# A change to a kernel

A Trainium2 kernel in raw Bass. Each change is traced through the code before it is run; then its result is given, and at the end why.

## The inputs

From the reference program:

~~~python
kernel_name = 'mk_early_fusion_embed_d1_tok_img256_r4_73974f'
~~~

The reference program's inputs, by name, type and shape:

~~~text
x: float32 [64, 64, 64, 3]
x_txt: int32 [64, 77]
L0_tok_fc0_w: float32 [3, 32]
L0_tok_fc0_b: float32 [32]
L0_tok_ln0_g: float32 [32]
L0_tok_ln0_b: float32 [32]
L0_tok_w1r: float32 [4, 32, 32, 12, 12]
L0_tok_w1i: float32 [4, 32, 32, 12, 12]
L0_tok_w2r: float32 [4, 32, 32, 12, 12]
L0_tok_w2i: float32 [4, 32, 32, 12, 12]
L0_tok_conv_w: float32 [4, 32, 32]
L0_tok_conv_b: float32 [4, 32]
L0_tok_ln_g: float32 [4, 32]
L0_tok_ln_b: float32 [4, 32]
L0_tok_fc1_w: float32 [32, 128]
L0_tok_fc1_b: float32 [128]
L0_tok_fc2_w: float32 [128, 64]
L0_tok_fc2_b: float32 [64]
L0_tok_fc3_w: float32 [64, 1]
L0_tok_fc3_b: float32 [1]
L0_txt_token_emb: float32 [8000, 64]
L0_txt_instr_emb: float32 [1024, 64]
L0_txt_arg_emb: float32 [1024, 64]
L0_txt_gamma: float32 [64]
L0_txt_beta: float32 [64]
L0_attn_W_qkv: float32 [192, 64]
L0_attn_W_proj: float32 [64, 64]
L0_attn_b_proj: float32 [64]
L0_attn_temperature: float32 [1]
L0_ffn_route_id: int32 [64]
L0_ffn_Wi: float32 [128, 64]
L0_ffn_bi: float32 [128]
L0_ffn_Wr: float32 [2, 16, 128, 128]
L0_ffn_br: float32 [2, 16, 128]
L0_ffn_Ws: float32 [2, 1, 128, 128]
L0_ffn_bs: float32 [2, 1, 128]
L0_ffn_Wo: float32 [64, 128]
L0_ffn_bo: float32 [64]
~~~

## The kernel

This version passes the check below. Parts that the changes do not touch are left out, as marked.

~~~python
import numpy as np
import concourse.bass as bass
from concourse import mybir
from contextlib import ExitStack, nullcontext
F32 = mybir.dt.float32
I32 = mybir.dt.int32
ALU = mybir.AluOpType
ACT = mybir.ActivationFunctionType
AX = mybir.AxisListType
IMGS, Y, X, C = 64, 64, 64, 32
PAIRS = IMGS // 2
KX, KYH = 12, 12
KY = 2 * KYH
MODES = KYH * KX
LAYERS = 4
CH = C // 2
STEM = 0
COUPLES = PAIRS // 2
TRIG = 2 * KX
EPS = 1e-5
TXT = 77
TOK = Y + TXT
TH = (TXT + 1) // 2
GATHERS = 8
WCH = MODES // COUPLES
ROWBUFS = 6
def at_least(eng, sem, value):
    if isinstance(value, int) and value <= 0:
        return
    eng.wait_ge(sem, value)
def waits_apart(eng, passed):
    eng.sem_inc(passed, 1)
def couple(step, i, per, pairs=2):
    for p in range(pairs):
        for j in range(per):
            step(i, p, j)
def each_step(eng, step, drain, per):
    couple(step, 0, per)
    couple(step, 1, per)
    with eng.Fori(2, COUPLES - 1) as i:
        couple(step, i, per)
    couple(step, COUPLES - 1, per)
    couple(step, COUPLES, per, drain)
def behind(i, p, j, lag, per):
    n, j = divmod(per * p + j - lag, per)
    i, p = i + n // 2, n % 2
    if isinstance(i, int) and not 0 <= i < COUPLES:
        return None
    return i, p, j
def token_network(nc, t, tokens):
    with ExitStack() as ctx:
        def sb(name, shape, dt=F32):
            return ctx.enter_context(nc.sbuf_tensor(name, shape, dt))
        def sem(name):
            return ctx.enter_context(nc.semaphore(name))
        h_dram = nc.dram_tensor("h_scratch", [PAIRS, 128, 16 * 128], F32).ap()
        g_dram = nc.dram_tensor("g_scratch", [KY, 2, IMGS, 2, 6 * CH * 2], F32).ap()
        wsb = sb("wsb", [128, MODES, 2, C])
        xsb = sb("xsb", [128, MODES, IMGS])
        hc = [sb(f"hc{p}", [128, 16, 128]) for p in range(2)]
        ho = [sb(f"ho{h}", [128, 8, 128]) for h in range(2)]
        hp = [sb(f"hp{p}", [128, 2, C, 2, 16]) for p in range(2)]
        zb = [sb(f"zb{p}", [128, 2, 512]) for p in range(2)]
        gin = sb("gin", [128, 4, 2, KX // 2, CH])
        gt = [sb(f"gt{p}", [128, CH, 4, 2, KX // 2]) for p in range(2)]
        asb = [sb(f"asb{p}", [128, 2 * KX, C, 2]) for p in range(2)]
        sq = [sb(f"sq{u}", [128, C + 1, 16]) for u in range(2)]
        sql = [sb(f"sql{u}", [128, 2, C + 1, 8]) for u in range(2)]
        zt = [sb(f"zt{h}", [128, 2, 512]) for h in range(2)]
        var = [sb(f"var{u}", [128, 16]) for u in range(2)]
        rstd = [sb(f"rstd{u}", [128, 16]) for u in range(2)]
        mhalf = sb("mhalf", [128, 16])
        sums, root, inv, step = ([sb(f"{n}{h}", [128, 2, 16]) for h in range(2)] for n in ("sums", "root", "inv", "step"))
        wmean = sb("wmean", [128, WCH, 2])
        gs = [flat[:, 768 * n:768 * n + 768].rearrange("p (g b s a c) -> p g b s a c", g=2, b=2, s=2, c=CH)
              for flat in (*(tile[:].rearrange("p u c v r -> p (u c v r)") for tile in hp), asb[1][:].rearrange("p x c s -> p (x c s)"))
              for n in range(2)]
# ... lines 78 to 83 stand in the diff
        cy = sb("cy", [128, KY])
        gbx = sb("gbx", [128, LAYERS, 2, C])
        dyi = sb("dyi", [128, 2, 32])
        ex = sb("ex", [128, 128])
        sgn = sb("sgn", [128, 1])
        side = sb("side", [128, 1])
        cw = sb("cw", [128, LAYERS, 2 * C])
        cwm = sb("cwm", [128, LAYERS, 2])
        cwl = sb("cwl", [128, 2 * C])
        cb = sb("cb", [64, LAYERS, C])
        cbm = sb("cbm", [64, LAYERS])
        f0 = sb("f0", [128, C, 16])
        f0m = sb("f0m", [128, 16])
        lnp = sb("lnp", [128, 2])
        stem_gb = sb("stem_gb", [128, 4])
        fc1 = sb("fc1", [128, 128])
        fc1b = sb("fc1b", [128, 1])
        fc2 = sb("fc2", [128, 64])
        fc2b = sb("fc2b", [128, 1])
        fc3 = sb("fc3", [128, 32])
        fc3b = sb("fc3b", [128, 1])
        state = sb("state", [128, TXT], I32)
        idx = sb("idx", [128, 3, TH], I32)
        emb = sb("emb", [128, TH, 64])
        txt_gb = sb("txt_gb", [128, 2, 64])
        tstat = sb("tstat", [128, TH])
        tmhalf = sb("tmhalf", [128, TH])
        PAD = 64
        add = [a1[:, b, 0:PAD + TXT] for b in range(2)]
        top = [a2[0][:, b, 0:PAD + TXT] for b in range(2)]
        pos, args = a1[:, 0, 256:256 + TXT], a2[0][:, 0, 256:256 + TXT]
        more = sb("more", [128, TH - 25, 64])
        by_row = lambda flat: flat.rearrange("p (a n) -> p a n", n=64)
        a2_rows = [by_row(tile[:].rearrange("p u n -> p (u n)")) for tile in a2]
        rows1 = [(slice(0, C), by_row(a1[:].rearrange("p y n -> p (y n)"))), (slice(C, TH), a2_rows[0][:, 0:TH - C])]
        rows2 = [(slice(0, 9), a2_rows[0][:, 7:16]), (slice(9, 25), a2_rows[1]), (slice(25, TH), more[:])]
        ps = ctx.enter_context(nc.psum_tensor("ps", [128, 8, 512], F32))
        def is_last(s):
            return isinstance(s, int) and s == LAYERS
        def main_ps(s, h, u):
            return ps[:, u if is_last(s) else 2 * h + u, :]
        t_mid, t_last = ps[:, 4, :], ps[:, 2, :]
        z_mid, z_last = [ps[:, 5 + c, :] for c in range(2)], [ps[:, 6 + c, 0:128] for c in range(2)]
        x_ps = ps[:, 6, 0:2 * MODES]
        a_ps = ps[:, 7, 0:8 * TRIG * 2]
        f1_ps, f2_ps, f3_ps = ps[:, 4:8, :], ps[:, 4:6, :], ps[:, 3, :]
        const_in = sem("const_in")
        late_in = sem("late_in")
        xin_ones = sem("xin_ones")
        small_step = sem("small_step")
        passed = sem("passed")
        zeroed = sem("zeroed")
        consts_ready = sem("consts_ready")
        xin_in = [sem(f"xin_in{p}") for p in range(2)]
        w_in = sem("w_in")
        w_mean = sem("w_mean")
        w_sub = sem("w_sub")
        w_cent = sem("w_cent")
        cw_ready = sem("cw_ready")
        main_ready = sem("main_ready")
        sq_ready = sem("sq_ready")
        var_ready = sem("var_ready")
        root_ready = sem("root_ready")
        newton = sem("newton")
        dc_ready = sem("dc_ready")
        rstd_ready = sem("rstd_ready")
        norm_ready = sem("norm_ready")
        gain_ready = sem("gain_ready")
        zt_ready = sem("zt_ready")
# ... lines 153 to 174 left out
        a2_ready = sem("a2_ready")
        f3_psr = sem("f3_psr")
# ... lines 177 to 188 left out
        late_loads = [(dyi, t["dyi"]), (ex, t["ex"]), (sgn, t["sgn"]), (side, t["side"]), (fc1, t["fc1_w"]), (fc1b, t["fc1_b"]),
                      (fc2, t["fc2_w"]), (fc2b, t["fc2_b"]), (fc3, t["fc3_w"]), (fc3b, t["fc3_b"])]
# ... lines 191 to 196 left out
        def where(i, p, h, lag):
            c = behind(i, p, h, lag, 2)
            return c and (2 * c[0] + c[1], c[2])
        def stored(eng, s, e):
            at_least(eng, g_out[e % ROWBUFS], 32 * (KY // 2 // ROWBUFS * (s - 1) + e // ROWBUFS))
# ... lines 202 to 227 left out
        def _(sp):
# ... lines 229 to 257 left out
            def stem_step(i, p, h):
                g = 2 * i + p
                if behind(i, p, h, 0, 2):
                    if p == 0 and h == 0:
                        load_w(0, i)
                    if h == 1 and (nxt := behind(i, p, 0, -4, 2)):
# ... lines 264 to 266 left out
                if c := where(i, p, h, 2):
# ... lines 268 to 286 left out
            def layer_pass(s):
                between(s, False)
                def step(i, p, h):
                    g = 2 * i + p
                    if p == 0 and h == 0 and behind(i, p, h, 0, 2):
                        load_w(s, i)
                    if nxt := where(i, p, h, -2):
# ... lines 294 to 296 left out
                    if h == 1 and behind(i, p, h, 0, 2) and (nxt := where(i, p, 0, -4)):
# ... lines 298 to 300 left out
                    if h == 0:
                        for lag in (3, 2):
                            if c := where(i, p, h, lag):
                                store_h(s, *c)
                each_step(sp, step, 2, 2)
            def last_pass(s):
                between(s, True)
                def step(i, p, h):
                    g = 2 * i + p
                    if behind(i, p, h, 0, 2) and (nxt := where(i, p, h, -4)):
# ... lines 311 to 317 left out
                    if h == 0 and (c := behind(i, p, 1, 4, 2)):
# ... lines 319 to 321 left out
                        for m in range(2):
                            for k in range(2):
                                for u in range(2):
                                    row = 32 * (2 * k + u)
                                    sp.dma_start(
                                        tokens[bass.ds(2 * n + m, 1)].rearrange("a y x -> (a y) x")[0:Y]
                                        .rearrange("(e k u v) x -> k u v e x", k=2, u=2, v=2)[k, u],
                                        hst[c[1]][row:row + 2].rearrange("v (e m x) -> v m e x", m=2, x=64)[:, m]
# ... lines 330 to 342 left out
        def _(pe):
            pe.wait_ge(const_in, NCONST)
            pe.wait_ge(consts_ready, CONSTS)
            def widen_stem(p, i, h):
                q = 2 * (2 * i + p) + h
                at_least(pe, norm_ready, 2 * q - 2)
# ... lines 349 to 403 left out
            def i1_last(b, g, h, e):
                if h == 0 and e == 0:
                    pe.wait_ge(gt_ready, rank(LAYERS, g) - PAIRS + 1)
                if isinstance(g, int):
                    at_least(pe, zl_ready, 8 * g + 4 * h + 2 * e)
# ... lines 409 to 412 left out
            def turn(s, b, g, h, k):
# ... lines 414 to 418 left out
                at_least(pe, hc_ready, n + k)
# ... lines 420 to 431 left out
            def f1(s, b, g, j):
# ... lines 433 to 436 left out
                at_least(pe, a_ready, 4 * rank(s, g) + j)
                for k in range(8):
                    for a in range(2):
                        for u in range(2):
                            row = 64 * a + 32 * u
                            last = nc.tensor.matmul(a_ps[row:row + 32, 2 * TRIG * k:2 * TRIG * k + 2 * TRIG],
                                                    hp[b][:, u, 8 * j + k].rearrange("p v r -> p (v r)"),
                                                    d1[:, a].rearrange("p x s -> p (x s)"),
                                                    start=True, stop=True, tile_position=(0, row))
                last.then_inc(a_psr, 1)
            def f2(s, b, g, m):
                if m == 0:
                    pe.wait_ge(a_ready, 4 * rank(s, g) + 4)
                    at_least(pe, x_ready, rank(s, g))
# ... lines 451 to 458 left out
            def stem():
                def step(i, p, h):
                    old, t = behind(i, p, h, 3, 2), behind(i, p, h, 2, 2)
                    if behind(i, p, h, 0, 2):
# ... lines 463 to 469 left out
                    if c := behind(i, p, h, 5, 2):
# ... lines 471 to 494 left out
                    if old:
                        turn(s, 0, g - 1, 0, 0)
                    if older:
                        with where_older(g):
                            f2(s, 0, g - 2, 1)
                    if old:
                        turn(s, 0, g - 1, 0, 1)
                    if here:
                        widen(s, 0, g, 1)
                        conv(s, 0, g, 1)
                    for j, piece in enumerate(((0, 6), (6, 11), (11, 16), None)):
                        if old:
                            f1(s, 0, g - 1, j)
                        if here and piece:
                            with where_next(g):
                                i1(s, g + 1, *piece)
                step(0)
                with pe.Fori(1, PAIRS) as g:
                    step(g)
                step(PAIRS)
                step(PAIRS + 1)
            def mix(s):
                before = KY // 2 * (s - 1)
                pe.wait_ge(x_ready, PAIRS * s)
                pe.wait_ge(w_cent, COUPLES * s)
                pe.wait_ge(hc_ready, 4 * PAIRS * s)
                waits_apart(pe, passed)
                for e in range(KY // 2):
                    if e >= 4:
                        for b in range(2):
                            pe.wait_ge(gs_ready[b], before + e - 3)
                        waits_apart(pe, passed)
                    for a in range(6):
                        for j in range(2):
                            for b in range(2):
                                k, mode = slice(64 * b, 64 * b + 64), KY * a + 2 * e + j
                                last = nc.tensor.matmul(
                                    ps[64 * j:64 * j + 64, 2 * (e % 4) + b, 64 * a:64 * a + 64],
                                    xsb[k, mode, :], wsb[k, mode].rearrange("k s c -> k (s c)"),
                                    start=True, stop=True, tile_position=(64 * b, 64 * j))
                    last.then_inc(mix_ready, 1)
                for b in range(2):
                    pe.wait_ge(gs_ready[b], KY // 2 * s)
                waits_apart(pe, passed)
            def fc1_rows(g, h, k):
                n = 4 * g + 2 * h + k
                pe.wait_ge(hc_ready, 4 * PAIRS * LAYERS + n + 1)
                at_least(pe, a2_ready, n)
                pe.wait_ge(zl_ready, batches_before(g, h, k))
                for y in range(4):
                    rows = slice(32 * y, 32 * y + 32)
                    last = nc.tensor.matmul(f1_ps[:, y, :], fc1[rows],
                                            ho[h][rows, 4 * k:4 * k + 4, :].rearrange("c a n -> c (a n)"),
                                            start=True, stop=True, tile_position=(32 * y, 0))
                last.then_inc(f1_psr, 1)
            def batches_before(g, h, k):
                n = 8 * g + 4 * h + 2 * k + 16
                return min(n, 8 * PAIRS) if isinstance(n, int) else n
            def fc2_rows(g, h, k):
                n = 4 * g + 2 * h + k
                for u in range(2):
                    pe.wait_ge(a1_ready, 2 * n + u + 1)
                    for v in range(2):
                        last = nc.tensor.matmul(f2_ps[64 * v:64 * v + 64, u, :], fc2[:], a1[:, 2 * u + v, :],
                                                start=True, stop=True, tile_position=(0, 64 * v))
                last.then_inc(f2_psr, 1)
            def fc3_rows(g, h):
                pe.wait_ge(a2_ready, 4 * g + 2 * h + 2)
                at_least(pe, hst_ready, 2 * g + h)
# ... lines 564 to 570 stand in the diff
                return 8 * (g - b) + 16 + 16 * (LAYERS - 1) * PAIRS * (1 - b)
            def last_pass(s):
                def step(i, p, h):
                    g = 2 * i + p
                    heads, c, nxt = where(i, p, h, 2), where(i, p, h, 1), where(i, p, h, -2)
# ... lines 576 to 586 stand in the diff
                            i1_last(1 - p, *nxt, k)
                        if c:
                            turn_last(*c, k)
                each_step(pe, step, 2, 2)
            stem()
            pe.wait_ge(late_in, NLATE)
            pe.wait_ge(dc_ready, 1)
            mix(1)
            with pe.Fori(1, LAYERS) as s:
                i1(s, 0, 0, 16)
                layer(s)
                mix(s + 1)
            for h in range(2):
                for e in range(2):
                    i1_last(0, 0, h, e)
            pe.wait_ge(zl_ready, 8)
            last_pass(LAYERS)
        @block.scalar
        def _(act):
            act.wait_ge(const_in, NCONST)
            act.wait_ge(consts_ready, CONSTS)
            def square(s, g, h, u):
                q = 2 * rank(s, g) + h
                act.wait_ge(main_ready, q + 1)
                at_least(act, var_ready, 2 * q + u - 1)
                if is_last(s):
                    dst = sql[u][:, :, 0:C, :].rearrange("p v c r -> p v (c r)")
                else:
                    dst = sq[u][:, 0:C, :].rearrange("p (v c) n -> p v (c n)", v=2)
                nc.scalar.activation(dst, main_ps(s, h, u).rearrange("p (v n) -> p v n", v=2), ACT.Square
                                     ).then_inc(sq_ready, 1)
            def gelu(s, g, h, u):
                if u == 0 and h == 0:
                    act.wait_ge(a_psr, 4 * rank(s, g))
                if u == 0 and h == 1:
                    act.wait_ge(t_ready, 4 * rank(s, g))
                act.wait_ge(zt_ready, 4 * (rank(s, g) - PAIRS) + 2 * h + u + 1)
                nc.scalar.activation(hp_unit(0, h, u), zt[h][:, u].rearrange("p (n r) -> p n r", r=8), ACT.Gelu
                                     ).then_inc(hp_ready, 1)
            def hc_copy(s, g, h, k):
                if k == 0:
                    at_least(act, h_out[h], 16 * rank(s, g))
                act.wait_ge(t_ready, 4 * rank(s, g) + 2 * h + k + 1)
                dst = ho[h][:, 4 * k:4 * k + 4].rearrange("p a n -> p (a n)")
                if s is STEM:
                    nc.scalar.activation(dst, t_mid, ACT.Identity, bias=stem_gb[:, 1:2], scale=stem_gb[:, 0:1]).then_inc(hc_ready, 1)
                else:
                    nc.scalar.copy(dst, t_mid).then_inc(hc_ready, 1)
            def stem_root(g, h):
                act.wait_ge(var_ready, 4 * g + 2 * h + 2)
                nc.scalar.activation(root[h][:], sums[h][:], ACT.Sqrt).then_inc(root_ready, 1)
            def affine(g, h, k):
                act.wait_ge(t_ready, 4 * rank(LAYERS, g) + 2 * h + k + 1)
                nc.scalar.activation(ho[h][:, 4 * k:4 * k + 4].rearrange("p a n -> p (a n)"), t_last, ACT.Identity,
                                     bias=lnp[:, 1:2], scale=lnp[:, 0:1]).then_inc(hc_ready, 1)
            def a_copy(s, b, g, j):
                act.wait_ge(a_psr, 4 * rank(s, g) + j + 1)
                nc.scalar.copy(asb[b][:, :, 8 * j:8 * j + 8, :].rearrange("p x g s -> p g x s"),
                               a_ps.rearrange("p (g x s) -> p g x s", g=8, s=2)).then_inc(a_ready, 1)
            def z_copy(s, g):
                act.wait_ge(z_psr, rank(s, g) - PAIRS + 1)
                nc.scalar.copy(z_part(zb[0], CH, CH), z_mid[1][0:64 + 2 * TRIG].rearrange("k (c e n) -> k c e n", c=CH, e=2)
                               ).then_inc(zb_ready[1], 1)
            def x_copy(s, g):
                act.wait_ge(x_psr, rank(s, g) + 1)
                dst, src = xsb[:, :, bass.ds(2 * g, 2)], x_ps.rearrange("p (m k) -> p k m", m=2)
                if s is STEM:
                    nc.scalar.activation(dst, src, ACT.Copy, scale=stem_gb[:, 2:3]).then_inc(x_ready, 1)
                else:
                    nc.scalar.copy(dst, src).then_inc(x_ready, 1)
            def coefficients(s, g, n):
                if n == 0:
                    act.wait_ge(gt_in[0], 96 * (rank(s, g) - PAIRS + 1))
                dst, src = gt[0][:, :, :, n, :], gin[:, :, n].rearrange("k m a c -> k c m a")
                if n == 0:
                    nc.scalar.copy(dst, src)
                else:
                    nc.scalar.activation(dst, src, ACT.Copy, scale=side[:]).then_inc(gt_ready, 1)
            def stem():
                def step(i, p, h):
                    g, t, old = 2 * i + p, where(i, p, h, 2), behind(i, p, h, 3, 2)
                    if behind(i, p, h, 0, 2):
                        square(STEM, g, h, 0)
                        square(STEM, g, h, 1)
                    if old:
                        a_copy(STEM, old[1], 2 * old[0] + old[1], 2 * old[2])
                    if t:
                        hc_copy(STEM, *t, 0)
                    if behind(i, p, h, 0, 2):
                        stem_root(g, h)
                    if old:
                        a_copy(STEM, old[1], 2 * old[0] + old[1], 2 * old[2] + 1)
                    if (c := where(i, p, h, 5)) and c[1] == 1:
                        x_copy(STEM, c[0])
                    if t:
                        hc_copy(STEM, *t, 1)
                each_step(act, step, 3, 2)
            def layer(s):
                def even(i, p):
                    here, old, older, nxt = (where(i, p, 0, lag) for lag in (0, 2, 4, -2))
                    if older:
                        hc_copy(s, older[0], 1, 0)
                    if here:
                        square(s, here[0], 0, 0)
                    if older:
                        hc_copy(s, older[0], 1, 1)
                    if here:
                        square(s, here[0], 0, 1)
                    if old:
                        gelu(s, old[0], 1, 0)
                        hc_copy(s, old[0], 0, 0)
                    if here and nxt:
                        coefficients(s, nxt[0], 0)
                    if old:
                        gelu(s, old[0], 1, 1)
                        hc_copy(s, old[0], 0, 1)
                    if older:
                        x_copy(s, older[0])
                    if here and nxt:
                        coefficients(s, nxt[0], 1)
                def odd(i, p):
                    here, old, nxt = (where(i, p, 0, lag) for lag in (0, 2, -2))
                    if here:
                        square(s, here[0], 1, 0)
                        square(s, here[0], 1, 1)
                    if old:
                        for j in range(4):
                            if j == 3 and nxt:
                                z_copy(s, nxt[0])
                            a_copy(s, 0, old[0], j)
                    elif nxt:
                        z_copy(s, nxt[0])
                    if here:
                        gelu(s, here[0], 0, 0)
                        gelu(s, here[0], 0, 1)
                each_step(act, lambda i, p, h: odd(i, p) if h else even(i, p), 2, 2)
            def mix(s):
                for e in range(KY // 2):
                    stored(act, s, e)
                    act.wait_ge(mix_ready, KY // 2 * (s - 1) + e + 1)
                    nc.scalar.copy(gs[e % ROWBUFS][:, :, 1], by_group(ps[:, 2 * (e % 4) + 1, 0:KX * C])).then_inc(gs_ready[1], 1)
                    if e > 0:
                        store_rows(act, s, e - 1, 1)
                store_rows(act, s, KY // 2 - 1, 1)
                all_stored(act, s)
                load_rows(act, 0, 0, 1)
            def conv_weights(s):
                act.wait_ge(main_ready, 2 * PAIRS * s)
                nc.scalar.copy(cwl[:], cw[:, bass.ds(s - 1, 1)].rearrange("p a n -> p (a n)")).then_inc(cw_ready, 1)
            def gelu1(g, h, k):
                act.wait_ge(f1_psr, 4 * g + 2 * h + k + 1)
                for u in range(2):
                    nc.scalar.activation(a1[:, 2 * u:2 * u + 2, :], f1_ps[:, 2 * u:2 * u + 2, :], ACT.Gelu, bias=fc1b[:]
# ... lines 740 to 754 stand in the diff
                            gelu2(*heads, k)
                        if c:
                            affine(*c, k)
                each_step(act, step, 2, 2)
            stem()
            act.sem_inc(hp_ready, 4 * PAIRS)
            act.wait_ge(late_in, NLATE)
            with act.Fori(1, LAYERS) as s:
                conv_weights(s)
                mix(s)
                for c in range(2):
                    coefficients(s, 0, c)
                z_copy(s, 0)
                layer(s)
            conv_weights(LAYERS)
            mix(LAYERS)
            for h in range(2):
                act.wait_ge(h_out[h], 16 * PAIRS * LAYERS)
            last_pass(LAYERS)
        @block.vector
        def _(dve):
            def text_rows():
                n = 0
                def link(*ins):
                    nonlocal n
                    for x in ins:
                        x.then_inc(scan, 1)
                    n += len(ins)
                    dve.wait_ge(scan, n)
                v = nc.vector
                link(*[v.memset(tile, 0.0) for tile in (*add, *top)], v.memset(idx[:], 0), v.memset(tmhalf[:], -0.5))
                dve.wait_ge(txt_in, 48)
                link(v.tensor_scalar(add[0][:, PAD + 1:], state[:, 0:TXT - 1], 5.0, None, ALU.is_equal))
                link(v.tensor_tensor(top[0][:, PAD:], add[0][:, PAD:], pos, ALU.mult))
                b = 0
                for d in (1, 2, 4, 8, 16, 32, 64):
                    link(v.tensor_tensor(add[1 - b][:, PAD:], add[b][:, PAD:], add[b][:, PAD - d:PAD - d + TXT], ALU.add),
                         v.tensor_tensor(top[1 - b][:, PAD:], top[b][:, PAD:], top[b][:, PAD - d:PAD - d + TXT], ALU.max))
                    b = 1 - b
                link(v.tensor_tensor(args, pos, top[b][:, PAD:], ALU.subtract))
                for half in range(2):
                    k, r, w = TH * half, slice(64 * half, 64 * half + 64), TH if half == 0 else TXT - TH
                    for m, src in enumerate((state[r, k:k + w], add[b][r, PAD + k:PAD + k + w], args[r, k:k + w])):
                        v.tensor_copy(idx[r, m, 0:w], src).then_inc(idx_ready, 1)
            def chained(n):
                def link(*ins):
                    nonlocal n
                    for x in ins:
                        x.then_inc(tnorm, 1)
                    n += len(ins)
                    dve.wait_ge(tnorm, n)
                return link
            def text_sum():
                v, wide, link = nc.vector, [128, TH, 64], chained(0)
                dve.wait_ge(gathered, 16 * 3 * TH)
                for rows in (rows1, rows2):
                    link(*[v.tensor_tensor(emb[:, piece], emb[:, piece], tile, ALU.add) for piece, tile in rows])
                link(v.tensor_reduce(tstat[:], emb[:], axis=AX.X, op=ALU.add))
                link(v.tensor_scalar(tstat[:], tstat[:], 1.0 / 64, None, ALU.mult))
                link(v.tensor_tensor(emb[:], emb[:], tstat[:].unsqueeze(2).to_broadcast(wide), ALU.subtract))
            def text_squares():
                v, link = nc.vector, chained(TNORM - 8)
                link(*[v.tensor_tensor(tile, emb[:, piece], emb[:, piece], ALU.mult) for piece, tile in rows1])
                link(*[v.tensor_reduce(tstat[:, piece], tile, axis=AX.X, op=ALU.add) for piece, tile in rows1])
                link(v.tensor_scalar(tstat[:], tstat[:], 1.0 / 64, EPS, ALU.mult, ALU.add))
            def text_end(n):
                v, wide = nc.vector, [128, TH, 64]
                if n == 0:
# ... lines 823 to 855 left out
            def reduce(s, g, h, u):
                n = 4 * rank(s, g) + 2 * h + u
                dve.wait_ge(sq_ready, n + 1)
                if s is STEM:
                    at_least(dve, root_ready, 2 * g + h - 1)
# ... lines 861 to 863 left out
                at_least(dve, rstd_ready, n - 1)
# ... lines 865 to 869 left out
            def normalise(s, g, h, u):
# ... lines 871 to 876 left out
                else:
                    at_least(dve, hp_ready, n - 3)
# ... lines 879 to 892 left out
            def stem_normalise(b, g, h, u):
                if u == 0:
                    dve.wait_ge(newton, 4 * (2 * g + h) + 4)
                    if h == 0:
                        at_least(dve, a_psr, 4 * (g - 1))
# ... lines 898 to 908 left out
            def bias(s, g, h, u):
# ... lines 910 to 917 left out
            def z_copy_last(b, g, h, e):
                dve.wait_ge(zl_psr, 4 * g + 2 * h + e + 1)
                for c in range(2):
                    nc.vector.tensor_copy(z_part_last(zb[b], CH * c + 8 * h + 4 * e, 4),
                                          z_last[c][0:64 + 2 * TRIG].rearrange("k (c n r) -> k c n r", c=4, r=8)
                                          ).then_inc(zl_ready, 1)
            def coefficients(b, g):
                dve.wait_ge(gt_in[b], 48 * (g - b) + 96 + 96 * (LAYERS - 1) * PAIRS * (1 - b))
                for n in range(2):
                    dst, src = gt[b][:, :, :, n, :], gin[:, :, n].rearrange("k m a c -> k c m a")
                    if n == 0:
                        nc.vector.tensor_copy(dst, src)
                    else:
                        nc.vector.tensor_scalar(dst, src, side[:], None, ALU.mult).then_inc(gt_ready, 1)
            def w_sum(s, i):
                dve.wait_ge(w_in, 16 * (COUPLES * s + i + 1))
                if not (isinstance(i, int) and i == 0 and s is STEM):
                    dve.wait_ge(w_cent, COUPLES * s + i)
                nc.vector.tensor_reduce(wmean[:], wsb[:, bass.ds(i * WCH, WCH)],
                                        axis=AX.X, op=ALU.add).then_inc(w_mean, 1)
            def stem():
                def step(i, p, h):
                    g, old = 2 * i + p, behind(i, p, h, 1, 2)
                    here = behind(i, p, h, 0, 2)
                    if old:
                        o = 2 * old[0] + old[1]
                        stem_scale(o, old[2])
                        for u in range(2):
                            stem_normalise(old[1], o, old[2], u)
                    if here:
                        for u in range(2):
                            reduce(STEM, g, h, u)
                    if p == 0 and h == 1 and here:
                        w_sum(STEM, i)
                for i in range(2):
                    couple(step, i, 2)
                text_rows()
                with dve.Fori(2, COUPLES) as i:
                    couple(step, i, 2)
                couple(step, COUPLES, 2, 3)
            def layer(s):
                def even(i, p):
                    here, old = where(i, p, 0, 0), where(i, p, 0, 1)
                    if old:
                        normalise(s, *old, 0)
                        gain(s, *old, 0)
                        bias(s, *old, 0)
                    if here:
                        reduce(s, *here, 0)
                    if old:
                        normalise(s, *old, 1)
                        gain(s, *old, 1)
                        bias(s, *old, 1)
                    if here:
                        reduce(s, *here, 1)
                def odd(i, p):
                    here, old = where(i, p, 1, 0), where(i, p, 1, 1)
                    if old:
                        normalise(s, *old, 0)
                        gain(s, *old, 0)
                        bias(s, *old, 0)
                    if here:
                        reduce(s, *here, 0)
                    if old:
                        normalise(s, *old, 1)
                    if here:
                        reduce(s, *here, 1)
                    if old:
                        gain(s, *old, 1)
                    if nxt := where(i, p, 0, -2):
                        z_copy(s, nxt[0])
                    if old:
                        bias(s, *old, 1)
                    if here and p == 0:
                        w_sum(s, i)
                each_step(dve, lambda i, p, h: odd(i, p) if h else even(i, p), 2, 2)
            def last_pass(s):
                def step(i, p, h):
# ... lines 996 to 1015 stand in the diff
                        text_end(2)
                each_step(dve, step, 2, 2)
            def out_copy(g, h, b):
                dve.wait_ge(f3_psr, 2 * g + h + 1)
                if h == 0:
                    at_least(dve, tok_out[b], 64 * (g - b))
                nc.vector.tensor_scalar(hst[b][:, 512 * h:512 * h + 512], f3_ps, fc3b[:], None, ALU.add).then_inc(hst_ready, 1)
            def mix(s):
                for e in range(KY // 2):
                    stored(dve, s, e)
                    dve.wait_ge(mix_ready, KY // 2 * (s - 1) + e + 1)
                    copy = nc.vector.tensor_copy(gs[e % ROWBUFS][:, :, 0], by_group(ps[:, 2 * (e % 4), 0:KX * C]))
                    if e == 0:
                        copy.then_inc(gs_part, 1)
                        dve.wait_ge(gs_part, s)
                        dc = gs[0][0:IMGS, :, 0, 0, 0, :]
                        copy = nc.vector.tensor_tensor(dc, dc, cb[:, bass.ds(s - 1, 1), :]
                                                       .rearrange("p a (g c) -> p (a g) c", g=2), ALU.add)
                    copy.then_inc(gs_ready[0], 1)
            stem()
            dve.wait_ge(x_ready, PAIRS)
            nc.vector.tensor_scalar(xsb[:, 0, :], xsb[:, 0, :], stem_gb[:, 3:4], None, ALU.add).then_inc(dc_ready, 1)
            dve.sem_inc(gain_ready, 4 * PAIRS)
            dve.wait_ge(late_in, NLATE)
            mix(1)
            text_sum()
            with dve.Fori(1, LAYERS) as s:
                z_copy(s, 0)
                layer(s)
                mix(s + 1)
            text_squares()
            coefficients(0, 0)
            for h in range(2):
                for e in range(2):
                    z_copy_last(0, 0, h, e)
            coefficients(1, 1)
            last_pass(LAYERS)
        @block.gpsimd
        def _(pool):
            nc.gpsimd.memset(gin[:], 0.0).then_inc(zeroed, 1)
            pool.wait_ge(const_in, NCONST)
            pool.wait_ge(consts_ready, CONSTS)
            def rstds(s, g, h, u):
                pool.wait_ge(var_ready, 4 * rank(s, g) + 2 * h + u + 1)
                nc.gpsimd.tensor_tensor(rstd[u][:], var[u][:], mhalf[:], ALU.pow).then_inc(rstd_ready, 1)
            def w_centre(s, i):
                k = COUPLES * s + i
                chunk = wsb[:, bass.ds(i * WCH, WCH)]
                if s is STEM and isinstance(i, int) and i == 0:
                    pool.wait_ge(late_in, NLATE)
                pool.wait_ge(w_mean, k + 1)
                waits_apart(pool, passed)
                nc.gpsimd.tensor_scalar(wmean[:], wmean[:], 1.0 / C, None, ALU.mult).then_inc(w_sub, 1)
                pool.wait_ge(w_sub, 2 * k + 1)
                nc.gpsimd.tensor_tensor(chunk, chunk, wmean[:].unsqueeze(3).to_broadcast([128, WCH, 2, C]),
                                        ALU.subtract).then_inc(w_sub, 1)
                pool.wait_ge(w_sub, 2 * k + 2)
                waits_apart(pool, passed)
                nc.gpsimd.tensor_tensor(chunk[:, :, 0, :], chunk[:, :, 0, :], sgn[:].unsqueeze(2).to_broadcast([128, WCH, C]),
                                        ALU.mult).then_inc(w_cent, 1)
            def run_pass(s, final=False):
                def step(i, p, h):
                    if behind(i, p, h, 0, 2):
                        for u in range(2):
                            rstds(s, 2 * i + p, h, u)
                        if p == 0 and h == 1 and not final:
                            w_centre(s, i)
                each_step(pool, step, 0, 2)
# ... lines 1084 to 1111 left out
def attention_and_experts(nc, t, tokens, out):
    with ExitStack() as ctx:
        def sb(name, shape, dt=F32):
            return ctx.enter_context(nc.sbuf_tensor(name, shape, dt))
# ... lines 1116 to 1164 left out
        ps = ctx.enter_context(nc.psum_tensor("pst", [128, 8, 512], F32))
# ... lines 1166 to 1222 left out
        def at(i, p, b, lag):
            return behind(i, p, b, lag, 3)
# ... lines 1225 to 1260 left out
        def _(pe):
# ... lines 1262 to 1264 left out
            def front1(i, p):
                g = num(i, p)
                pe.wait_ge(xn_ready, g + 1)
                at_least(pe, h1_ready, g - 2)
# ... lines 1269 to 1272 left out
            def front2(i, p):
                g = num(i, p)
                pe.wait_ge(xT_ready, g + 1)
                at_least(pe, v_ready, g)
# ... lines 1277 to 1286 left out
            def scores(i, p, b):
# ... lines 1288 to 1291 left out
                at_least(pe, sm_ready, k)
# ... lines 1293 to 1300 left out
            def turn(i, p, b):
                k = 3 * num(i, p) + b
                pe.wait_ge(exp_ready, k + 1)
                at_least(pe, pT_ready, k)
# ... lines 1305 to 1308 left out
            def values(i, p, b):
                k = 3 * num(i, p) + b
                pe.wait_ge(pT_ready, k + 1)
                if b == 0:
                    pe.wait_ge(v_ready, num(i, p) + 1)
                    at_least(pe, osb_ready, num(i, p))
# ... lines 1315 to 1334 left out
            def back_y(i, p):
                g = num(i, p)
                pe.wait_ge(yn_ready, g + 1)
                at_least(pe, fin_ready, g)
# ... lines 1339 to 1397 left out
        def _(act):
            act.wait_ge(t_zero, 4)
            act.wait_ge(t_const, 16 * len(loads))
            def xT_copy(i, p):
                g = num(i, p)
                act.wait_ge(xT_psr, g + 1)
                at_least(act, v_psr, g)
# ... lines 1405 to 1407 left out
            def qk_copy(i, p):
                g = num(i, p)
                act.wait_ge(k_psr, g + 1)
                at_least(act, km_ready, 2 * g)
# ... lines 1412 to 1423 left out
            def pT_copy(i, p, b):
                k = 3 * num(i, p) + b
                act.wait_ge(p_psr, k + 1)
                at_least(act, o_psr, k)
# ... lines 1428 to 1434 left out
            def relu_in(i, p):
                act.wait_ge(f_psr, 3 * num(i, p) + 1)
                nc.scalar.activation(ff[0][:].rearrange("k b m n -> k (b m n)"), ff_ps[:, 0:384], ACT.Relu, bias=bi[:]
                                     ).then_inc(f_ready, 1)
            def relu_layer(i, p, l):
                act.wait_ge(f_psr, 3 * num(i, p) + l + 2)
                for m in range(2):
                    last = nc.scalar.activation(ff[l + 1][:, :, m, :], ff_ps[:, 192 * m:192 * m + 192]
                                                .rearrange("k (b n) -> k b n", b=3), ACT.Relu, bias=wc[p][:, l, m, HID:HID + 1])
# ... lines 1444 to 1473 left out
        def _(dve):
# ... lines 1475 to 1502 left out
            def norm1(i, p):
                g = num(i, p)
                dve.wait_ge(xs_in[p], 32 * (i + 1))
                norm(xs[p], xn, xsq, st1, mu1, va1, c1, 1, va1_ready, g,
                     lambda: at_least(dve, xT_psr, g))
            def norm1_end(i, p):
                norm_end(xn, rs1, rs1_ready, xn_ready, num(i, p))
            def with_mask(i, p, b):
                k = 3 * num(i, p) + b
                dve.wait_ge(s_psr, k + 1)
                at_least(dve, p_psr, k - 1)
# ... lines 1514 to 1518 left out
            def row_max(i, p, b):
                k = 3 * num(i, p) + b
                dve.wait_ge(sm_ready, k + 1)
                at_least(dve, sub_ready, k - 1)
                n = (3 * p + b) % 2
                nc.vector.tensor_reduce(mx[n][:], sm[n][:], axis=AX.X, op=ALU.max).then_inc(mx_ready, 1)
            def o_norm(i, p):
# ... lines 1526 to 1530 left out
                at_least(dve, oT_psr, g)
# ... lines 1532 to 1534 left out
            def residual(i, p):
# ... lines 1536 to 1538 left out
                at_least(dve, h1b_ready, g - 1)
# ... lines 1540 to 1542 left out
                norm(h1[p], yn, ysq, st2, mu2, va2, c2, 0, va2_ready, g,
                     lambda: at_least(dve, yT_psr, g))
            def weights(i, p):
                g = num(i, p)
                at_least(dve, y_psr, g - 1)
# ... lines 1548 to 1552 left out
            def final(i, p):
# ... lines 1554 to 1556 left out
                at_least(dve, fin_out[p], 32 * i)
# ... lines 1558 to 1589 left out
        def _(pool):
# ... lines 1591 to 1598 left out
            def keys(i, p, m):
                g = num(i, p)
                if m == 0:
                    pool.wait_ge(k_ready, g + 1)
                    at_least(pool, s_psr, 3 * (g - 1))
# ... lines 1604 to 1611 left out
            def with_bias(i, p):
                g = num(i, p)
                pool.wait_ge(h1_ready, g + 1)
                at_least(pool, fin_ready, g - 1)
# ... lines 1616 to 1636 left out
def layouts(inp):
# ... lines 1638 to 1671 left out
    fc3 = np.zeros((2, 64, 32), np.float32)
    for y in range(2):
        fc3[y, :, y] = f("L0_tok_fc3_w")[:, 0]
    out["fc3_w"] = fc3.reshape(128, 32)
# ... lines 1676 to 1684 left out
    for b_ in range(3):
# ... lines 1686 to 1688 left out
        for m in range(2):
            mask[64 * m:64 * m + BLK, b_] = np.where(far, -1e30, 0)
    out["mask"] = mask
    head = np.where(np.arange(64)[:, None] // HD == np.arange(HEADS), HD ** -0.5, 0)
# ... lines 1693 to 1710 left out
    weight = np.where(kx == 0, 1.0, 2.0)[:, None] / (64 * 64)
# ... lines 1712 to 1739 left out
~~~

## The check

Each version is built for the chip and then run in the instruction-level simulator with its race detector on. The run must end, and the outputs must be finite and agree with the reference within bounds. A version can fail by a data race, a semaphore race, a deadlock, NaN or inf, wrong values, a read of memory that it has not written, or a refusal by the build. The simulator fills memory that was never written with NaN and refuses most reads of bytes that still belong to an earlier tile.

## Change 1, to the kernel above

~~~diff
--- before.py
+++ after.py
@@ -78,6 +78,7 @@
         xin = [sb(f"xin{p}", [128, 2, 128]) for p in range(2)]
         a1 = sb("a1", [128, 4, 512])
         a2 = [sb(f"a2{k}", [128, 2, 512]) for k in range(2)]
+        a2h = [a2, [sb(f"a2h{k}", [128, 2, 512]) for k in range(2)]]
         hst = [wsb[:, 16 * p:16 * p + 16].rearrange("p m s c -> p (m s c)") for p in range(2)]
         ident = sb("ident", [128, 128])
         d1 = sb("d1", [128, 2, 2 * KX, 2])
@@ -564,7 +565,7 @@
                 for k in range(2):
                     for u in range(2):
                         row = 32 * (2 * k + u)
-                        last = nc.tensor.matmul(f3_ps[row:row + 32], fc3[:], a2[k][:, u, :],
+                        last = nc.tensor.matmul(f3_ps[row:row + 32], fc3[:], a2h[h][k][:, u, :],
                                                 start=True, stop=True, tile_position=(0, row))
                 last.then_inc(f3_psr, 1)
             def loaded_last(b, g):
@@ -576,11 +577,11 @@
                     for k in range(2):
                         if heads:
                             fc1_rows(*heads, k)
-                        if k == 0 and (d := where(i, p, h, 3)):
-                            fc3_rows(*d)
-                        if k == 1 and behind(i, p, h, 0, 2):
+                        if k == 0 and behind(i, p, h, 0, 2):
                             widen(s, p, g, h)
                             conv(s, p, g, h)
+                        if k == 1 and (d := where(i, p, h, 3)):
+                            fc3_rows(*d)
                         if heads:
                             fc2_rows(*heads, k)
                         if nxt:
@@ -740,15 +741,15 @@
                                          ).then_inc(a1_ready, 1)
             def gelu2(g, h, k):
                 act.wait_ge(f2_psr, 4 * g + 2 * h + k + 1)
-                at_least(act, f3_psr, 2 * g + h)
-                nc.scalar.activation(a2[k][:], f2_ps, ACT.Gelu, bias=fc2b[:]).then_inc(a2_ready, 1)
+                at_least(act, f3_psr, 2 * g + h - 1)
+                nc.scalar.activation(a2h[h][k][:], f2_ps, ACT.Gelu, bias=fc2b[:]).then_inc(a2_ready, 1)
             def last_pass(s):
                 def step(i, p, h):
                     heads, c = where(i, p, h, 2), where(i, p, h, 1)
                     for k in range(2):
                         if heads:
                             gelu1(*heads, k)
-                        if k == 1 and behind(i, p, h, 0, 2):
+                        if k == 0 and behind(i, p, h, 0, 2):
                             square(s, 2 * i + p, h, 0)
                             square(s, 2 * i + p, h, 1)
                         if heads:
@@ -996,20 +997,19 @@
                     c, nxt = where(i, p, h, 1), where(i, p, h, -2)
                     if c:
                         normalise(s, *c, 0)
-                    if d := where(i, p, h, 3):
-                        out_copy(*d, 1 - p if h else p)
-                    if c:
                         normalise(s, *c, 1)
-                    if nxt:
-                        z_copy_last(1 - p, *nxt, 0)
-                    if h == 1 and (soon := where(i, p, 0, -4)):
-                        coefficients(p, soon[0])
                     if behind(i, p, h, 0, 2):
                         reduce(s, 2 * i + p, h, 0)
                     if nxt:
-                        z_copy_last(1 - p, *nxt, 1)
+                        z_copy_last(1 - p, *nxt, 0)
                     if behind(i, p, h, 0, 2):
                         reduce(s, 2 * i + p, h, 1)
+                    if h == 1 and (soon := where(i, p, 0, -4)):
+                        coefficients(p, soon[0])
+                    if d := where(i, p, h, 3):
+                        out_copy(*d, 1 - p if h else p)
+                    if nxt:
+                        z_copy_last(1 - p, *nxt, 1)
                     if isinstance(i, int) and i == 1 and p == 0:
                         text_end(h)
                     if isinstance(i, int) and i == 1 and p == 1 and h == 0:
~~~

### Trace

1. Hunks in order.
 - Hunk 1: adds `a2h = [a2, [...]]`, two new SBUF tensors `a2h0`, `a2h1` of [128, 2, 512] fp32.
 - Hunk 2: `fc3_rows` reads `a2h[h][k]` instead of `a2[k]`.
 - Hunk 3: in PE `last_pass`, `widen`/`conv` move from k=1 to k=0 and `fc3_rows` moves from k=0 to k=1 (banks 0, 1 and 3).
 - Hunk 4: `gelu2` waits `f3_psr` for `2 * g + h - 1` and writes `a2h[h][k]`; the two `square` calls move from k=1 to k=0.
 - Hunk 5: DVE order becomes normalise 0, normalise 1, reduce 0, z_copy 0, reduce 1, coefficients, out_copy, z_copy 1.

2. Does the SBUF still hold? Bytes per partition:
 - wsb 36864, xsb 36864, hc 16384, ho 8192, hp 16384, zb 8192: 122880.
 - gin 3072, gt 6144, asb 12288, sq 4224, sql 4224, zt 8192: 161024.
 - var, rstd, mhalf 320; sums to step 1024; wmean 72; xin 2048; a1 8192; a2 8192: 180872.
 - ident 512, d1 384, cy 96, gbx 1024, dyi 256, ex 512, sgn and side 8, cw 1024, cwm 32, cwl 256, cb 512, cbm 16, f0 2048, f0m 64, lnp 8, stem_gb 16: 187640.
 - fc weights and biases 908, state 308, idx 468, emb 9984, txt_gb 512, tstat and tmhalf 312, more 3584: 203716.
 
 The new pair is 8192, giving 211908. The Trainium skill's SBUF page leaves about 208 KiB, 212992 bytes, usable. Rounding each small tensor to 32 bytes adds about 252, giving 212160. It fits by under 1 KiB, provided that the left-out lines hold no further `sb`.

3. Number half-steps q = 2g+h. At step q, heads is q-2, c is q-1, d is q-3 and nxt is q+2. Is the two-way a2 correct? `gelu2(q-2, k)` writes `a2h[parity of q]`. Its previous reader is `fc3_rows(q-4)`. The new wait is `f3_psr >= q-3`, meaning fc3 of halves 0 to q-4 have finished, exactly that reader. For q=2 the value is -1 and `at_least` skips it; for q=3 it is 0; for q=4 it is 1, fc3 of half 0. `fc3_rows(q-3)` reads the other parity and waits `a2_ready >= 2(q-3)+2`, both gelu2 of q-3. Writer and reader choose the set by the h of the same half. The names agree, and both new tensors are written before being read.

4. Aliases: `a2_rows` cover only the old a2. The new set has no text use. The first a2 write is gelu2(0,0), behind `fc1_rows`' `zl_ready` wait for 16. DVE raises that only after `text_squares`. No hazard there.

5. PE at a middle step, say q=10: fc1(8,0), widen/conv(10), fc2(8,0), i1_last(12,0), turn_last(9,0), fc1(8,1), fc3(7), fc2(8,1), i1_last(12,1), turn_last(9,1). ACT: gelu1(8,0), square(10,0), square(10,1), gelu2(8,0), affine(9,0), gelu1(8,1), gelu2(8,1), affine(9,1). DVE: normalise(9,0/1), reduce(10,0), z_copy(12,0), reduce(10,1), out_copy(7), z_copy(12,1).

6. Is there a cycle? fc1(8,1) waits `zl_ready >= 32+2+16 = 50`. Halves 0 to 11 give 48, so it needs z_copy(12,0). That copy now stands behind reduce(10,0), which needs square(10,0), which needs `main_ready` 11 from conv(10). Conv(10) is now ahead of fc1(8,1) on PE, so the moved block is required and present. square(10,0) follows gelu1(8,0), whose fc1(8,0) is already issued. square(10,1) needs `var_ready >= 2*10+1-1 = 20`, from reduce(9,1) in step 9.

7. out_copy(7) waits `f3_psr` 8, from fc3(7), after fc1(8,1), whose z_copy(12,0) precedes out_copy on DVE. fc3(7) waits `hst_ready >= 7`, from out_copy(6) in step 9. fc3(7) reaches bank 3 only after that read. z_copy(12,1) then awaits i1_last(12,1), which PE reaches without needing DVE again except through turn_last(9,0) and its normalise, done first. This chain is acyclic.

8. Coefficients run at odd q for the pair of half q+3, whose i1_last comes at step q+1, waiting `gt_ready`. They follow reduce(q,1) now. They depend on gin loads from SP, whose lines 311–317 are left out. SP's token store at an even step q needs out_copy(q-3), in DVE step q, before the odd step's coefficients. out_copy's own `tok_out` wait is on a store of two pairs earlier. No loop shows.

9. Banks 4 to 7: fc2(8,0) waits both `a1_ready` values, so gelu1 has finished with banks 4–7 before fc2 writes 4 and 5 and i1_last writes 6 and 7. fc1(8,1) waits `a2_ready >= 17`, gelu2(8,0) having read banks 4 and 5, and z_copy(12,0) having read 6 and 7. These orders survive.

10. Banks 0 and 1: `main_ps` in the last pass uses bank u for both h, so widen(q) must follow normalise(q-1,1). Formerly turn_last(q-1,0) and, from q=2, fc1(q-2,1) came before widen on PE and could have implied this; now only fc1(q-2,0) precedes. Its wait, 4q+8, reaches DVE's step q-1 and does not cover normalise(q-1). So widen needs its own `norm_ready` wait. The body of `widen` for the layers lies in lines 349–403, left out. `widen_stem` does carry one: `at_least(pe, norm_ready, 2 * q - 2)`. The question stays open, though the visible sibling states its bank wait. Such a wait would close no cycle, since both normalise calls now open the DVE step.

11. zb: z_copy(q+2, ·) writes `zb[1-p]`, last read by widen of pair g-1, earlier on PE than i1_last(q+2). Since PE matmuls complete in order, `zl_psr` covers it. rstd[u]: the pool overwrites it after reduce(q,u), which follows normalise(q-1,u) in DVE's strict FIFO.

12. Ends. q=0: conv(0), i1_last(2,0), and DVE reduce(0,0), z_copy(2,0); no heads, no stall. q=64, 65: fc1 of 62, 63 waits min(.., 256), and z copies total 4*64 = 256; conv, square and reduce are all off together. q=66: fc3(63), out_copy(63).

13. Weighing: the riskiest new access is widen(q) into banks 0 and 1 ahead of turn_last(q-1,0), whose closing line is not printed; a missing `norm_ready` wait would make a data race. The other new access, gelu2 into `a2h[h][k]`, is closed by `at_least(act, f3_psr, 2 * g + h - 1)`. Space is tight but sums to fit. The printed lines point to a pass.

Verdict before the run: it passes the check (chance of passing: 70 in 100).

### Result

The version passed the check. It also gave the right result on a Trainium2 chip.

## Why change 1 passed

A near version deadlocked:

~~~text
DeadlockException: Deadlock detected!
simulate(): machine quiescent with 20 timeline(s) still parked — deadlock:
  core 0 I-10672: parked on SemWait { wait: SyncWait { sync_type: semaphore, id: 116, ant_name: Some("var_ready"), wait_mode: sem_ge_imm, wait_value: Some(521), wait_reg: None }, receive_overhead_ns: 35 }
  core 0 I-4756: parked on SemWait { wait: SyncWait { sync_type: semaphore, id: 158, ant_name: Some("a2_ready"), wait_mode: sem_ge_imm, wait_value: Some(3), wait_reg: None }, receive_overhead_ns: 12 }
[cut]
~~~

From that version to this one:

~~~diff
--- before.py
+++ after.py
@@ -79,4 +79,5 @@
         a1 = sb("a1", [128, 4, 512])
         a2 = [sb(f"a2{k}", [128, 2, 512]) for k in range(2)]
+        a2h = [a2, [sb(f"a2h{k}", [128, 2, 512]) for k in range(2)]]
         hst = [wsb[:, 16 * p:16 * p + 16].rearrange("p m s c -> p (m s c)") for p in range(2)]
         ident = sb("ident", [128, 128])
@@ -565,5 +566,5 @@
                     for u in range(2):
                         row = 32 * (2 * k + u)
-                        last = nc.tensor.matmul(f3_ps[row:row + 32], fc3[:], a2[k][:, u, :],
+                        last = nc.tensor.matmul(f3_ps[row:row + 32], fc3[:], a2h[h][k][:, u, :],
                                                 start=True, stop=True, tile_position=(0, row))
                 last.then_inc(f3_psr, 1)
@@ -741,6 +742,6 @@
             def gelu2(g, h, k):
                 act.wait_ge(f2_psr, 4 * g + 2 * h + k + 1)
-                at_least(act, f3_psr, 2 * g + h)
-                nc.scalar.activation(a2[k][:], f2_ps, ACT.Gelu, bias=fc2b[:]).then_inc(a2_ready, 1)
+                at_least(act, f3_psr, 2 * g + h - 1)
+                nc.scalar.activation(a2h[h][k][:], f2_ps, ACT.Gelu, bias=fc2b[:]).then_inc(a2_ready, 1)
             def last_pass(s):
                 def step(i, p, h):
~~~

The change moves `fc3_rows` behind `fc1_rows(*heads, 1)` on PE. The riskiest wait is ACT's on `f3_psr` in `gelu2`.

The near version already has the moved order, but one `a2` pair and `at_least(act, f3_psr, 2 * g + h)`. In step 3, `gelu2` of half 1, k=0 (g=0, h=1) waits for `f3_psr` 1, which is `fc3_rows` of half 0. PE issues that only after `fc1_rows` of half 1, k=1. There n = 4·0+2·1+1 = 3, and `at_least(pe, a2_ready, n)` needs the third `gelu2`, the very one waiting.

The message shows that wait: `a2_ready` at 3. Its `var_ready` 521 is likely the pool's `rstds`: 4·(4·32)+8+1 is half 4, u=0, a step not reached.

This version waits for `2 * g + h - 1`: 0 for half 1, so `at_least` emits nothing; 1 for half 2, whose fc3 of half 0 was issued a step earlier. `a2h[h][k]` makes the looser wait safe, since fc3 of the previous half reads the other set. The rule, from the code: on one in-order queue, an instruction must not sit behind a wait that needs its own increment.

The trace in hindsight. The forecast was right. Step 3 decided it: the looser wait names exactly the old reader of the same set. Steps 7 and 9 hold the other halves of the cycle (fc3 after fc1; `a2_ready >= 17`), but no step joins them to show that `f3_psr` could lock.

Step 6, "`main_ready` 11" and "`var_ready >= 20`": with rank as 32·s+g, which 521 supports, the waits are 267 and 532; the relation holds.

Step 9, "waits both `a1_ready` values" before writing 4 and 5: bank 4 is written after the first alone; still safe, as the second `gelu1` reads banks 6 and 7.

Steps 8 and 10 rested on left-out lines; the pass settles the `widen` and gin doubts for the simulator, and step 2's space doubt for the build.

To carry over. When a consumer is moved later on an in-order queue, check every wait now ahead of it for a producer that waits on that consumer. If a second buffer loosens such a wait, check that the new count still names the last reader of the same buffer.
